# Layer 0 of the two-layer graph-attention kernel: the place of the softmax scaling of h in the vector engine's trip, and the order of work in the tensor engine's trip

A Trainium2 kernel in raw Bass, reviewed for correctness before it was run.

## The reference

~~~python
import numpy as np
import jax
import jax.numpy as jnp
def _softmax(x, axis=-1):
    return jax.nn.softmax(x, axis=axis)
def _gelu(x):
    return jax.nn.gelu(x, approximate=True)
def _silu(x):
    return jax.nn.silu(x)
def _sigmoid(x):
    return jax.nn.sigmoid(x)
def _layernorm(x, axis=-1, eps=1e-05):
    m = jnp.mean(x, axis=axis, keepdims=True)
    v = jnp.var(x, axis=axis, keepdims=True)
    return (x - m) / jnp.sqrt(v + eps)
def _scatter_add(tgt, idx, src, axis=0):
    return tgt.at[idx].add(src)
def _segment_sum(src, seg, n):
    return jax.ops.segment_sum(src, seg, n)
kernel_name = 'mk_adj_preln_d2_adj_r2_98bc9c'
def setup_inputs(seed: int=0):
    np.random.seed(seed)
    _w = jnp.asarray
    def _rec_inputs():
        import jax
        import jax.numpy as jnp
        _gk = jax.random.key(seed)
        x = -0.0002928 + 1 * jax.random.normal(jax.random.fold_in(_gk, 1), (16, 512, 128), jnp.float32)
        _w = (1.0 + jnp.arange(512, dtype=jnp.float32)) ** (-0.5)
        _w = _w / _w.mean()
        _pij = jnp.clip(0.0078125 * _w[:, None] * _w[None, :], 0.0, 1.0)
        _a = jax.random.uniform(jax.random.fold_in(_gk, 2), (16, 512, 512)) < _pij
        adj = _a.astype(jnp.int32)
        return (x, adj)
    x, adj = _rec_inputs()
    def _L0_gnn_setup():
        import jax, jax.numpy as jnp
        import numpy as np
        ALPHA = 0.2
        NEG_BIG = -9000000000000000.0
        key = jax.random.key(seed)
        k1, k2, k3, k4 = jax.random.split(key, 4)
        bs, N, Fin, Fout = (4, 2048, 128, 128)
        inp = jax.random.normal(k1, (bs, N, Fin), dtype=jnp.float32)
        adj = jax.random.randint(k2, (bs, N, N), 0, 2, dtype=jnp.int32)
        W = jax.random.normal(k3, (Fin, Fout), dtype=jnp.float32) * (1.414 / np.sqrt(Fin))
        a = jax.random.normal(k4, (2 * Fout, 1), dtype=jnp.float32) * 0.1
        return {'input': inp, 'adj': adj, 'W': W, 'a': a}
    _L0_gnn_all = _L0_gnn_setup()
    _L0_gnn_in = {k: v for k, v in _L0_gnn_all.items() if k in ('W', 'a')}
    del _L0_gnn_all
    def _L1_gnn_setup():
        import jax, jax.numpy as jnp
        import numpy as np
        B, S, D = (64, 256, 128)
        def _leaky(x):
            return jnp.where(x >= 0, x, 0.2 * x)
        key = jax.random.key(seed)
        k = jax.random.split(key, 6)
        stdv = 1.0 / np.sqrt(D)
        return {'hidden': jax.random.normal(k[0], (B, S, D), dtype=jnp.float32), 'adj': jax.random.randint(k[1], (B, S, S), 0, 5, dtype=jnp.int32), 'a0': jax.random.uniform(k[2], (D, 1), jnp.float32, -stdv, stdv), 'a1': jax.random.uniform(k[3], (D, 1), jnp.float32, -stdv, stdv), 'a2': jax.random.uniform(k[4], (D, 1), jnp.float32, -stdv, stdv), 'a3': jax.random.uniform(k[5], (D, 1), jnp.float32, -stdv, stdv), 'bias': jnp.zeros((D,), dtype=jnp.float32)}
    _L1_gnn_all = _L1_gnn_setup()
    _L1_gnn_in = {k: v for k, v in _L1_gnn_all.items() if k in ('a0', 'a1', 'a2', 'a3', 'bias')}
    del _L1_gnn_all
    return {'x': x, 'adj': adj, 'L0_gnn_W': _L0_gnn_in['W'], 'L0_gnn_a': _L0_gnn_in['a'], 'L1_gnn_a0': _L1_gnn_in['a0'], 'L1_gnn_a1': _L1_gnn_in['a1'], 'L1_gnn_a2': _L1_gnn_in['a2'], 'L1_gnn_a3': _L1_gnn_in['a3'], 'L1_gnn_bias': _L1_gnn_in['bias']}
def reference(x, adj, L0_gnn_W, L0_gnn_a, L1_gnn_a0, L1_gnn_a1, L1_gnn_a2, L1_gnn_a3, L1_gnn_bias):
    import jax
    import jax.numpy as jnp
    def _L0_gnn_ref(input, adj, W, a):
        import jax, jax.numpy as jnp
        import numpy as np
        ALPHA = 0.2
        NEG_BIG = -9000000000000000.0
        h = jnp.matmul(input, W)
        Fout = W.shape[1]
        a1 = a[:Fout, 0]
        a2 = a[Fout:, 0]
        f1 = jnp.einsum('bnf,f->bn', h, a1)
        f2 = jnp.einsum('bnf,f->bn', h, a2)
        e = jax.nn.leaky_relu(f1[:, :, None] + f2[:, None, :], negative_slope=ALPHA)
        logits = jnp.where(adj > 0, e, NEG_BIG)
        attention = jax.nn.softmax(logits, axis=1)
        h_prime = jnp.matmul(attention, h)
        return jax.nn.elu(h_prime)
    def _L1_gnn_ref(hidden, adj, a0, a1, a2, a3, bias):
        import jax, jax.numpy as jnp
        import numpy as np
        B, S, D = (64, 256, 128)
        def _leaky(x):
            return jnp.where(x >= 0, x, 0.2 * x)
        h = hidden
        def e_of(a):
            return _leaky(jnp.einsum('bid,bjd->bij', h * a[:, 0], h))
        e0, e1, e2, e3 = (e_of(a0), e_of(a1), e_of(a2), e_of(a3))
        neg_inf = jnp.float32(-jnp.finfo(e0.dtype).max)
        alpha = jnp.where(adj == 1, e0, neg_inf)
        alpha = jnp.where(adj == 2, e1, alpha)
        alpha = jnp.where(adj == 3, e2, alpha)
        alpha = jnp.where(adj == 4, e3, alpha)
        alpha = jax.nn.sigmoid(alpha)
        return jnp.einsum('bij,bjd->bid', alpha, h) + bias
    h = jnp.maximum(_layernorm(x, axis=-1), 0.0)
    x = x + _L0_gnn_ref(h, adj, L0_gnn_W, L0_gnn_a)
    h = jnp.maximum(_layernorm(x, axis=-1), 0.0)
    x = x + _L1_gnn_ref(h, adj, L1_gnn_a0, L1_gnn_a1, L1_gnn_a2, L1_gnn_a3, L1_gnn_bias)
    return x
_drawn_inputs = setup_inputs
def setup_inputs(seed=0):
    import zlib
    import numpy as np
    out = dict(_drawn_inputs(seed))
    spreads = {'L1_gnn_bias': (0.0, 0.1)}
    factors = {}
    for name, (base, spread) in spreads.items():
        noise = np.random.default_rng([zlib.crc32(name.encode()), seed]).standard_normal(out[name].shape)
        drawn = base * np.exp(spread * noise) if base else spread * noise
        out[name] = jnp.asarray(drawn.astype(out[name].dtype))
    for name, factor in factors.items():
        out[name] = (out[name] * factor).astype(out[name].dtype)
    return out
~~~

## The kernel before

This version passed the check below.

~~~python
from contextlib import ExitStack
import concourse.bass as bass
from concourse import mybir
P = 128
ALU = mybir.AluOpType
ACT = mybir.ActivationFunctionType
F32 = mybir.dt.float32
BF16 = mybir.dt.bfloat16
I32 = mybir.dt.int32
F32R = mybir.dt.float32r
AX = mybir.AxisListType
SLOPE = 0.2
EPS = 1e-5
BIG = float(2 ** 55)
def at_least(value):
    return max(value, 0) if isinstance(value, int) else value
class Batch:
    def __init__(self, i, k):
        self.inside = i is not None
        self.n = k if i is None else 2 * i + k
        self.q = k % 2
        self.half = k // 2 if i is None else i + k // 2
def build(nc, x, adj, W, a, a0, a1, a2, a3, bias, out):
    B, N, D = x.shape
    C = N // P
    STAT = 6
    assert N == 4 * P and D == P and B % 2 == 0
    x_rows = x.rearrange("b (p c) d -> p b c d", c=C)
    adj_rows = adj.rearrange("b (p c) j -> p b c j", c=C)
    out_rows = out.rearrange("b (p c) d -> p b c d", c=C)
    with ExitStack() as ctx:
        def sb(name, shape, dt=F32):
            return ctx.enter_context(nc.sbuf_tensor(name, shape, dt))
        def sem(name):
            return ctx.enter_context(nc.semaphore(name))
        rows = sb("rows", [P, B, C, D])
        codes = sb("codes", [P, B, C, N], BF16)
        excess = sb("excess", [P, B])
        W_wide = sb("W_wide", [P, D + 1])
        WT = sb("WT", [P, P])
        a_cols = sb("a_cols", [P, 2])
        wa1_twice = sb("wa1_twice", [P, 64])
        ones = sb("ones", [P, 1])
        ones_r = sb("ones_r", [64, P], F32R)
        gate = sb("gate", [P, 4])
        bias_col = sb("bias_col", [P, 1])
        ident = sb("ident", [P, P])
        ident_bf = sb("ident_bf", [P, P], BF16)
        minus_one = sb("minus_one", [P, 1])
        minus_half = sb("minus_half", [P, C])
        odd = sb("odd", [P, 1])
        flag = sb("flag", [1, 1], I32)
        stats = sb("stats", [P, C, STAT])
        mean_var = sb("mean_var", [P, 2, C, 2])
        var_eps = sb("var_eps", [P, 2, C])
        rstd = sb("rstd", [P, 2, C])
        xn = sb("xn", [P, 2, C, D])
        pen = sb("pen", [P, 2, C, N], BF16)
        h2 = sb("h2", [P, 2, C, D])
        hT = sb("hT", [P, 2, N])
        ahT = sb("ahT", [P, 2, N])
        h_parts = sb("h_parts", [P, 2, 2, N], F32R)
        ah_parts = sb("ah_parts", [P, 2, 2, N], F32R)
        f1_parts = sb("f1_parts", [64, N], F32R)
        f2_x4 = sb("f2_x4", [P, C])
        top = sb("top", [P, C])
        neg_top = sb("neg_top", [P, C])
        total = sb("total", [P, C])
        inv_total = sb("inv_total", [P, C])
        logit = sb("logit", [P, 2, C, N])
        prob = sb("prob", [P, 2, C, N])
        hn = sb("hn", [P, C, D])
        oexp = sb("oexp", [P, N])
        orelu = sb("orelu", [P, N])
        u = sb("u", [P, N])
        y = sb("y", [P, N])
        res = sb("res", [P, 2, C, D])
        ps = ctx.enter_context(nc.psum_tensor("ps", [P, 8, 512], F32))
        S_BANK, H_BANK, T_BANK, F_BANK, O_BANK, H3_BANK, OT_BANK = 0, 2, 4, 5, 6, 7, 7
        psT, psF, psO, psOT = (ps[:, n, :] for n in (T_BANK, F_BANK, O_BANK, OT_BANK))
        psT_rows, psOT_rows = (t.rearrange("p (c d) -> p c d", c=C) for t in (psT, psOT))
        H_WIDE = D + 1
        assert (C - 1) * H_WIDE <= 512 and 2 * H_WIDE <= 512
        def h_most(b):
            return ps[:, H_BANK + b.q, 0:(C - 1) * H_WIDE].rearrange("p (c e) -> p c e", c=C - 1)
        def h_last(b):
            return ps[:, H3_BANK, b.q * H_WIDE:(b.q + 1) * H_WIDE]
        dve_tick, pool_tick, sp_tick, act_tick = (sem(n) for n in ("dve_tick", "pool_tick", "sp_tick", "act_tick"))
        weights_in = sem("weights_in")
        params_in = sem("params_in")
        consts = sem("consts")
        wa1_clear = sem("wa1_clear")
        WT_ps = sem("WT_ps")
        WT_sb = sem("WT_sb")
        wa_ps = sem("wa_ps")
        wide_sb = sem("wide_sb")
        x_in = [sem(f"x_in{q}") for q in range(2)]
        adj_in = [sem(f"adj_in{q}") for q in range(2)]
        bn0, mv0, ve0, rstd0, xn0 = (sem(n) for n in ("bn0", "mv0", "ve0", "rstd0", "xn0"))
        xT0, hT0, f1_ps, f1_high, f1_sb, f2_sb, h_ps = (sem(n) for n in (
            "xT0", "hT0", "f1_ps", "f1_high", "f1_sb", "f2_sb", "h_ps"))
        pen0 = sem("pen0")
        s_ps, relu0, leaky0, top_sb = (sem(n) for n in ("s_ps", "relu0", "leaky0", "top_sb"))
        prob0, inv_sb, hn_sb = (sem(n) for n in ("prob0", "inv_sb", "hn_sb"))
        o_ps0, elu_parts, capped, u_sb, oT0, rows0 = (sem(n) for n in (
            "o_ps0", "elu_parts", "capped", "u_sb", "oT0", "rows0"))
        watched, odd_sb, flag_ps = sem("watched"), sem("odd_sb"), sem("flag_ps")
        bn1, mv1, ve1, rstd1, xn1, h2_sb, pen1 = (sem(n) for n in (
            "bn1", "mv1", "ve1", "rstd1", "xn1", "h2_sb", "pen1"))
        xT1, h_high, h_low, ahT1, ah_high, ah_low = (sem(n) for n in (
            "xT1", "h_high", "h_low", "ahT1", "ah_high", "ah_low"))
        e_ps, relu1, leaky1, prob1 = (sem(n) for n in ("e_ps", "relu1", "leaky1", "prob1"))
        o_ps1, y_sb, oT1, res_sb = (sem(n) for n in ("o_ps1", "y_sb", "oT1", "res_sb"))
        stored = [sem(f"stored{q}") for q in range(2)]
        flag_sb = sem("flag_sb")
        g_turn, g_adj, g_bn, g_mv, g_ve, g_rstd, g_xn, g_h2 = (sem(n) for n in (
            "g_turn", "g_adj", "g_bn", "g_mv", "g_ve", "g_rstd", "g_xn", "g_h2"))
        g_xT, g_hT, g_pen, g_ahT, g_e, g_relu, g_leaky, g_prob = (sem(n) for n in (
            "g_xT", "g_hT", "g_pen", "g_ahT", "g_e", "g_relu", "g_leaky", "g_prob"))
        g_o, g_y, g_oT, g_res, g_stored = (sem(n) for n in ("g_o", "g_y", "g_oT", "g_res", "g_stored"))
        g_codes, g_pens = codes[:, 0, :, :], [codes[:, 1 + k, :, :] for k in range(4)]
        block = ctx.enter_context(nc.Block())
        LEAD, TAIL = 2, 2
        FIRST, LAST = 4, B - LEAD
        def steps(eng, layer0, layer1, change):
            for t in range(-LEAD, FIRST):
                layer0(None, t)
            with eng.Fori(FIRST // 2, LAST // 2) as i:
                for s in range(2):
                    layer0(i, s)
            layer0(None, LAST)
            change()
            for t in range(2, FIRST):
                layer1(None, t)
            with eng.Fori(FIRST // 2, LAST // 2) as i:
                for s in range(2):
                    layer1(i, s)
            for t in range(LAST, B + TAIL):
                layer1(None, t)
        def is_start(b):
            return isinstance(b.n, int) and b.n < 2
        def ahead(i, t):
            return (0, Batch(i, t + LEAD)) if has(i, t + LEAD) else (1, Batch(None, t + LEAD - B))
        def ahead1(i, t):
            return has(i, t + LEAD) and not is_start(Batch(i, t + LEAD))
        def has(i, k):
            return i is not None or 0 <= k < B
        def back_rows(b):
            return psOT_rows if isinstance(b.n, int) and b.n >= B - 2 else psT_rows
        def batch_rows(n):
            return rows[:, n, :, :] if isinstance(n, int) else rows[:, bass.ds(n, 1), :, :].rearrange("p b c d -> p (b c) d")
        def batch_codes(n):
            return codes[:, n, :, :] if isinstance(n, int) else codes[:, bass.ds(n, 1), :, :].rearrange("p b c j -> p (b c) j")
        def dram_batch(t, n):
            return t[:, n, :, :] if isinstance(n, int) else t[:, bass.ds(n, 1), :, :].rearrange("p b c d -> p (b c) d")
        WEIGHTS, PARAMS = 3, 5
        KINDS = 4
        @block.sync
        def _(sp):
            def load_x(b):
                sp.dma_start(batch_rows(b.n), dram_batch(x_rows, b.n)).then_inc(x_in[b.q], 16)
            def store(b):
                sp.wait_ge(res_sb, b.n + 1)
                sp.sem_inc(sp_tick, 1)
                sp.dma_start(dram_batch(out_rows, b.n), res[:, b.q, :, :]).then_inc(stored[b.q], 16)
            for q in range(2):
                load_x(Batch(None, q))
            with nc.allow_non_contiguous_dma(reason="one number to a partition, once"):
                for k, g in enumerate((a0, a1, a2, a3)):
                    sp.dma_start(gate[:, k:k + 1], g).then_inc(params_in, 16)
                sp.dma_start(bias_col[:, :], bias.rearrange("(d o) -> d o", o=1)).then_inc(params_in, 16)
            with sp.Fori(1, B // 2) as i:
                for q in range(2):
                    sp.wait_ge(x_in[q], 16 * i)
                    sp.sem_inc(sp_tick, 1)
                    load_x(Batch(i, q))
            for q in range(2):
                store(Batch(None, q))
            with sp.Fori(1, B // 2) as i:
                for q in range(2):
                    sp.wait_ge(stored[q], 16 * i)
                    sp.sem_inc(sp_tick, 1)
                    store(Batch(i, q))
            for q in range(2):
                sp.wait_ge(stored[q], 16 * (B // 2))
            sp.wait_ge(flag_sb, 1)
            with sp.If(sp.value_load(flag[0:1, 0:1], min_val=0, max_val=1) > 0):
                sp.sem_inc(g_turn, 1)
                with sp.Fori(0, B) as n:
                    sp.wait_ge(g_res, n + 1)
                    sp.sem_inc(sp_tick, 1)
                    sp.dma_start(dram_batch(out_rows, n), res[:, 0, :, :]).then_inc(g_stored, 16)
                    sp.wait_ge(g_stored, 16 * n + 16)
                    sp.sem_inc(g_turn, 1)
            sp.end_ifs()
        @block.gpsimd
        def _(pool):
            nc.gpsimd.memset(wa1_twice[:, :], 0.0).then_inc(wa1_clear, 1)
            nc.gpsimd.memset(ones[:, :], 1.0).then_inc(consts, 1)
            nc.gpsimd.memset(ones_r[:, :].bitcast(F32), 1.0).then_inc(consts, 1)
            nc.gpsimd.memset(minus_one[:, :], -1.0).then_inc(consts, 1)
            nc.gpsimd.memset(minus_half[:, :], -0.5).then_inc(consts, 1)
            nc.gpsimd.memset(ident[:, :], 0.0).then_inc(consts, 1)
            nc.gpsimd.memset(ident_bf[:, :], 0.0).then_inc(consts, 1)
            pool.wait_ge(consts, 6)
            for t in (ident, ident_bf):
                nc.gpsimd.affine_select(out=t[:, :], in_=t[:, :], compare_op=ALU.not_equal, fill=1.0, base=0,
                                        pattern=[[-1, P]], channel_multiplier=1).then_inc(consts, 1)
            def load_adj(b):
                pool.wait_ge(adj_in[b.q], 16 * b.half)
                pool.dma_start(batch_codes(b.n), dram_batch(adj_rows, b.n)).then_inc(adj_in[b.q], 16)
            def deviation(b, mv, ve, rs):
                pool.wait_ge(mv, b.n + 1)
                pool.sem_inc(pool_tick, 1)
                nc.gpsimd.tensor_scalar(var_eps[:, b.q, :], mean_var[:, b.q, :, 1], EPS, None,
                                        ALU.add).then_inc(ve, 1)
                pool.wait_ge(ve, b.n + 1)
                nc.gpsimd.tensor_tensor(rstd[:, b.q, :], var_eps[:, b.q, :], minus_half[:, :],
                                        ALU.pow).then_inc(rs, 1)
            def layer0(i, t):
                if has(i, t - 2):
                    b = Batch(i, t - 2)
                    pool.wait_ge(elu_parts, b.n + 1)
                    pool.wait_ge(oT0, b.n)
                    pool.sem_inc(pool_tick, 1)
                    nc.gpsimd.tensor_scalar(oexp[:, :], oexp[:, :], 1.0, None, ALU.min).then_inc(capped, 1)
                    pool.wait_ge(capped, b.n + 1)
                    nc.gpsimd.tensor_tensor(u[:, :], oexp[:, :], orelu[:, :], ALU.add).then_inc(u_sb, 1)
                if t < B:
                    layer, b = ahead(i, t)
                    if layer == 0:
                        load_adj(b)
                    deviation(b, (mv0, mv1)[layer], (ve0, ve1)[layer], (rstd0, rstd1)[layer])
            def layer1(i, t):
                if ahead1(i, t):
                    deviation(Batch(i, t + 2), mv1, ve1, rstd1)
                if has(i, t + 1):
                    b = Batch(i, t + 1)
                    pool.wait_ge(ahT1, b.n + 1)
                    pool.wait_ge(e_ps, at_least(2 * (b.n - 1)))
                    pool.sem_inc(pool_tick, 1)
                    nc.gpsimd.tensor_copy(ah_parts[:, b.q, 0, :], ahT[:, b.q, :]).then_inc(ah_high, 1)
                    pool.wait_ge(ah_high, b.n + 1)
                    nc.gpsimd.tensor_tensor(ah_parts[:, b.q, 1, :], ahT[:, b.q, :], ah_parts[:, b.q, 0, :].bitcast(F32),
                                            ALU.subtract).then_inc(ah_low, 1)
            def change():
                layer0(None, B - 1)
                layer0(None, B)
                layer1(None, -1)
                layer1(None, 0)
                layer0(None, B + 1)
                layer1(None, 1)
            steps(pool, layer0, layer1, change)
            pool.wait_ge(flag_sb, 1)
            with pool.If(pool.value_load(flag[0:1, 0:1], min_val=0, max_val=1) > 0):
                with pool.Fori(0, B) as n:
                    pool.wait_ge(g_turn, n + 1)
                    pool.sem_inc(pool_tick, 1)
                    pool.dma_start(g_codes, dram_batch(adj_rows, n)).then_inc(g_adj, 16)
                    pool.wait_ge(g_mv, n + 1)
                    pool.sem_inc(pool_tick, 1)
                    nc.gpsimd.tensor_scalar(var_eps[:, 0, :], mean_var[:, 0, :, 1], EPS, None, ALU.add).then_inc(g_ve, 1)
                    pool.wait_ge(g_ve, n + 1)
                    nc.gpsimd.tensor_tensor(rstd[:, 0, :], var_eps[:, 0, :], minus_half[:, :], ALU.pow).then_inc(g_rstd, 1)
            pool.end_ifs()
        @block.vector
        def _(dve):
            def moments(layer, b):
                if layer == 0:
                    dve.wait_ge(x_in[b.q], 16 * (b.half + 1))
                else:
                    dve.wait_ge(rows0, b.n + 1)
                dve.wait_ge((mv0, mv1)[layer], b.n)
                if layer == 1 and is_start(b):
                    dve.wait_ge(mv0, B)
                dve.sem_inc(dve_tick, 1)
                for c in range(C):
                    last = nc.vector.bn_stats(stats[:, c, :], batch_rows(b.n)[:, c, :])
                last.then_inc((bn0, bn1)[layer], 1)
            def merge(layer, b):
                dve.wait_ge((xn0, xn1)[layer], at_least(b.n - 1))
                if layer == 1 and is_start(b):
                    dve.wait_ge(xn0, B)
                dve.wait_ge((bn0, bn1)[layer], b.n + 1)
                dve.sem_inc(dve_tick, 1)
                for c in range(C):
                    last = nc.vector.bn_aggr(mean_var[:, b.q, c, :], stats[:, c, :])
                last.then_inc((mv0, mv1)[layer], 1)
            def normalise(layer, b):
                dve.wait_ge((xT0, xT1)[layer], at_least(b.n - 1))
                if layer == 1:
                    dve.wait_ge(h2_sb, at_least(b.n - 1))
                    if is_start(b):
                        dve.wait_ge(xT0, B)
                dve.wait_ge((rstd0, rstd1)[layer], b.n + 1)
                for c in range(C):
                    last = nc.vector.tensor_scalar(xn[:, b.q, c, :], batch_rows(b.n)[:, c, :], mean_var[:, b.q, c, 0:1],
                                                   rstd[:, b.q, c:c + 1], ALU.subtract, ALU.mult)
                last.then_inc((xn0, xn1)[layer], 1)
            def penalty(b, compare, value, done):
                nc.vector.tensor_scalar(pen[:, b.q, :, :], batch_codes(b.n), value, -BIG, compare,
                                        ALU.mult).then_inc(done, 1)
            def weights():
                dve.wait_ge(WT_ps, 1)
                nc.vector.tensor_copy(WT[:, :], psT[:, 0:P]).then_inc(WT_sb, 1)
                dve.wait_ge(wa_ps, 1)
                dve.wait_ge(wa1_clear, 1)
                for column in (0, 32):
                    nc.vector.tensor_copy(wa1_twice[:, column:column + 1], psF[:, 0:1]).then_inc(wide_sb, 1)
                nc.vector.tensor_copy(W_wide[:, D:D + 1], psF[:, 1:2]).then_inc(wide_sb, 1)
            def scale_h(i, t):
                if has(i, t - 1):
                    b = Batch(i, t - 1)
                    dve.wait_ge(prob0, C * (b.n + 1))
                    nc.vector.reciprocal(inv_total[:, :], total[:, :]).then_inc(inv_sb, 1)
                    dve.wait_ge(inv_sb, b.n + 1)
                    dve.wait_ge(h_ps, b.n + 1)
                    dve.wait_ge(o_ps0, b.n)
                    nc.vector.tensor_tensor(hn[:, 0:C - 1, :], h_most(b)[:, :, 0:D],
                                            inv_total[:, 0:C - 1].unsqueeze(2).to_broadcast([P, C - 1, D]), ALU.mult)
                    nc.vector.tensor_scalar(hn[:, C - 1, :], h_last(b)[:, 0:D], inv_total[:, C - 1:C], None,
                                            ALU.mult).then_inc(hn_sb, 1)
            def finish0(i, t):
                if has(i, t - 2):
                    b = Batch(i, t - 2)
                    dve.wait_ge(oT0, b.n + 1)
                    nc.vector.scalar_tensor_tensor(batch_rows(b.n), back_rows(b), -1.0, batch_rows(b.n),
                                                   ALU.add, ALU.add).then_inc(rows0, 1)
            def scores(i, t):
                for c in range(C):
                    if has(i, t):
                        b = Batch(i, t)
                        if c == 0:
                            dve.wait_ge(prob0, C * b.n)
                        dve.wait_ge(relu0, C * b.n + c + 1)
                        dve.sem_inc(dve_tick, 1)
                        nc.vector.tensor_tensor_reduce(logit[:, b.q, c, :], ps[:, S_BANK + c % 2, :],
                                                       logit[:, b.q, c, :], -SLOPE, 3.0e38, ALU.add, ALU.min,
                                                       neg_top[:, c:c + 1]).then_inc(leaky0, 1)
                    if c == 1:
                        moments(*ahead(i, t))
                    if c == 2:
                        merge(*ahead(i, t))
            def layer0(i, t):
                scale_h(i, t)
                scores(i, t)
                if i is None and t == -LEAD:
                    weights()
                if has(i, t + 1):
                    b = Batch(i, t + 1)
                    dve.wait_ge(adj_in[b.q], 16 * (b.half + 1))
                    dve.wait_ge(s_ps, at_least(C * (b.n - 1)))
                    penalty(b, ALU.is_le, 0.0, pen0)
                    dve.wait_ge(f1_high, b.n + 1)
                    nc.vector.tensor_tensor(f1_parts[32:64, :], psF[32:64, :], f1_parts[32:64, :].bitcast(F32),
                                            ALU.subtract).then_inc(f1_sb, 1)
                normalise(*ahead(i, t))
                finish0(i, t)
                if has(i, t + 1):
                    b = Batch(i, t + 1)
                    dve.wait_ge(h_ps, b.n + 1)
                    dve.wait_ge(relu0, C * b.n)
                    nc.vector.tensor_scalar(f2_x4[:, 0:C - 1], h_most(b)[:, :, D], 4.0, None, ALU.mult)
                    nc.vector.tensor_scalar(f2_x4[:, C - 1:C], h_last(b)[:, D:D + 1], 4.0, None,
                                            ALU.mult).then_inc(f2_sb, 1)
            def leaky_sum(b, pair):
                two = slice(2 * pair, 2 * pair + 2)
                dve.wait_ge(relu1, 2 * b.n + pair + 1)
                nc.vector.tensor_tensor(logit[:, b.q, two, :], ps[:, S_BANK + 2 * pair:S_BANK + 2 * pair + 2, :],
                                        logit[:, b.q, two, :], ALU.add).then_inc(leaky1, 1)
            def layer1(i, t):
                if ahead1(i, t):
                    moments(1, Batch(i, t + 2))
                    merge(1, Batch(i, t + 2))
                if has(i, t + 1):
                    b = Batch(i, t + 1)
                    dve.wait_ge(h_high, b.n + 1)
                    dve.wait_ge(ah_low, at_least(b.n - 1))
                    nc.vector.tensor_scalar(ahT[:, b.q, :], psT, 0.0, gate[:, 0:1], ALU.max, ALU.mult).then_inc(ahT1, 1)
                    dve.wait_ge(e_ps, at_least(2 * (b.n - 1)))
                    nc.vector.scalar_tensor_tensor(h_parts[:, b.q, 1, :], psT, 0.0,
                                                   h_parts[:, b.q, 0, :].bitcast(F32), ALU.max,
                                                   ALU.subtract).then_inc(h_low, 1)
                if has(i, t):
                    leaky_sum(Batch(i, t), 0)
                if has(i, t + 1):
                    b = Batch(i, t + 1)
                    if is_start(b):
                        dve.wait_ge(s_ps, C * B)
                    dve.wait_ge(adj_in[b.q], 16 * (b.half + 1))
                    penalty(b, ALU.not_equal, 1.0, pen1)
                if has(i, t):
                    b = Batch(i, t)
                    dve.wait_ge(xn1, b.n + 1)
                    dve.wait_ge(o_ps1, at_least(b.n - 1))
                    nc.vector.tensor_scalar(h2[:, b.q, :, :], xn[:, b.q, :, :], 0.0, None, ALU.max).then_inc(h2_sb, 1)
                if ahead1(i, t):
                    normalise(1, Batch(i, t + 2))
                if has(i, t):
                    leaky_sum(Batch(i, t), 1)
                if has(i, t - 2):
                    b = Batch(i, t - 2)
                    dve.wait_ge(oT1, b.n + 1)
                    dve.wait_ge(stored[b.q], 16 * b.half)
                    nc.vector.tensor_tensor(res[:, b.q, :, :], psOT_rows, batch_rows(b.n), ALU.add).then_inc(res_sb, 1)
            def change():
                scale_h(None, B - 1)
                scores(None, B - 1)
                finish0(None, B - 1)
                scale_h(None, B)
                normalise(1, Batch(None, 1))
                dve.wait_ge(params_in, 16 * PARAMS)
                layer1(None, -1)
                layer1(None, 0)
                finish0(None, B)
                layer1(None, 1)
                finish0(None, B + 1)
            steps(dve, layer0, layer1, change)
            dve.wait_ge(watched, B)
            nc.vector.tensor_reduce(odd[:, :], excess[:, :], AX.X, ALU.max).then_inc(odd_sb, 1)
            dve.wait_ge(flag_ps, 1)
            nc.vector.tensor_scalar(flag[:, :], psF[0:1, 0:1], 0.0, None, ALU.is_gt).then_inc(flag_sb, 1)
            dve.wait_ge(flag_sb, 1)
            with dve.If(dve.value_load(flag[0:1, 0:1], min_val=0, max_val=1) > 0):
                with dve.Fori(0, B) as n:
                    dve.wait_ge(g_turn, n + 1)
                    for c in range(C):
                        last = nc.vector.bn_stats(stats[:, c, :], batch_rows(n)[:, c, :])
                    last.then_inc(g_bn, 1)
                    dve.wait_ge(g_bn, n + 1)
                    dve.sem_inc(dve_tick, 1)
                    for c in range(C):
                        last = nc.vector.bn_aggr(mean_var[:, 0, c, :], stats[:, c, :])
                    last.then_inc(g_mv, 1)
                    dve.wait_ge(g_rstd, n + 1)
                    for c in range(C):
                        last = nc.vector.tensor_scalar(xn[:, 0, c, :], batch_rows(n)[:, c, :], mean_var[:, 0, c, 0:1],
                                                       rstd[:, 0, c:c + 1], ALU.subtract, ALU.mult)
                    last.then_inc(g_xn, 1)
                    dve.wait_ge(g_xn, n + 1)
                    nc.vector.tensor_scalar(h2[:, 0, :, :], xn[:, 0, :, :], 0.0, None, ALU.max).then_inc(g_h2, 1)
                    dve.wait_ge(g_adj, 16 * n + 16)
                    for k in range(KINDS):
                        last = nc.vector.tensor_scalar(g_pens[k], g_codes, float(k + 1), -BIG, ALU.not_equal, ALU.mult)
                    last.then_inc(g_pen, 1)
                    dve.wait_ge(g_hT, n + 1)
                    for k in range(KINDS):
                        nc.vector.tensor_scalar(ahT[:, 0, :], psT, 0.0, gate[:, k:k + 1], ALU.max,
                                                ALU.mult).then_inc(g_ahT, 1)
                        dve.wait_ge(g_relu, KINDS * n + k + 1)
                        nc.vector.tensor_tensor(logit[:, 0, :, :], ps[:, S_BANK:S_BANK + C, :], logit[:, 0, :, :],
                                                ALU.add).then_inc(g_leaky, 1)
                    dve.wait_ge(g_oT, n + 1)
                    nc.vector.tensor_tensor(res[:, 0, :, :], psOT_rows, batch_rows(n), ALU.add).then_inc(g_res, 1)
            dve.end_ifs()
        @block.scalar
        def _(act):
            def exponentials(b, c):
                act.wait_ge(leaky0, C * b.n + c + 1)
                if c == 0:
                    act.wait_ge(hn_sb, b.n)
                    act.wait_ge(o_ps0, at_least(b.n - 1))
                nc.scalar.activation(prob[:, b.q, c, :], logit[:, b.q, c, :], ACT.Exp, bias=neg_top[:, c:c + 1],
                                     scale=-1.0, accum_out=total[:, c:c + 1]).then_inc(prob0, 1)
            def layer0(i, t):
                for c in range(C):
                    if has(i, t):
                        b = Batch(i, t)
                        if c == 0:
                            act.wait_ge(f2_sb, b.n + 1)
                            act.wait_ge(prob0, at_least(C * (b.n - 1)))
                        act.wait_ge(s_ps, C * b.n + c + 1)
                        nc.scalar.activation(logit[:, b.q, c, :], ps[:, S_BANK + c % 2, :], ACT.Relu,
                                             bias=f2_x4[:, c:c + 1], scale=4.0).then_inc(relu0, 1)
                    if c == 1 and has(i, t + 1):
                        b = Batch(i, t + 1)
                        act.wait_ge(xT0, b.n + 1)
                        act.wait_ge(h_ps, b.n)
                        nc.scalar.activation(hT[:, 0, :], psT, ACT.Relu).then_inc(hT0, 1)
                    if c == 1 and has(i, t):
                        exponentials(Batch(i, t), 0)
                if has(i, t + 1):
                    b = Batch(i, t + 1)
                    act.wait_ge(f1_ps, b.n + 1)
                    act.wait_ge(s_ps, C * b.n)
                    nc.scalar.activation(f1_parts[:, :], psF[0:64, :], ACT.Copy).then_inc(f1_high, 1)
                if has(i, t):
                    for c in range(1, C):
                        exponentials(Batch(i, t), c)
                if has(i, t - 1):
                    b = Batch(i, t - 1)
                    act.wait_ge(o_ps0, b.n + 1)
                    act.wait_ge(u_sb, b.n)
                    nc.scalar.activation(oexp[:, :], psO, ACT.Exp)
                    nc.scalar.activation(orelu[:, :], psO, ACT.Relu).then_inc(elu_parts, 1)
            def layer1(i, t):
                if has(i, t + 1):
                    b = Batch(i, t + 1)
                    act.wait_ge(xT1, b.n + 1)
                    act.wait_ge(e_ps, at_least(2 * (b.n - 1)))
                    nc.scalar.activation(h_parts[:, b.q, 0, :], psT, ACT.Relu).then_inc(h_high, 1)
                if has(i, t):
                    b = Batch(i, t)
                    if is_start(b):
                        act.wait_ge(prob0, C * B)
                        act.wait_ge(o_ps0, B)
                    for pair in range(2):
                        act.wait_ge(prob1, at_least(2 * (b.n - 2) + pair + 1))
                        act.wait_ge(e_ps, 2 * b.n + pair + 1)
                        nc.scalar.activation(logit[:, b.q, 2 * pair:2 * pair + 2, :],
                                             ps[:, S_BANK + 2 * pair:S_BANK + 2 * pair + 2, :], ACT.Relu,
                                             scale=4.0).then_inc(relu1, 1)
                    for pair in range(2):
                        if pair == 1:
                            act.wait_ge(pen1, b.n + 1)
                            act.sem_inc(act_tick, 1)
                            nc.scalar.activation(batch_codes(b.n), batch_codes(b.n), ACT.Relu, bias=minus_one[:, 0:1],
                                                 accum_out=excess[:, b.n:b.n + 1] if isinstance(b.n, int) else
                                                 excess[:, bass.ds(b.n, 1)]).then_inc(watched, 1)
                        act.wait_ge(leaky1, 2 * b.n + pair + 1)
                        act.wait_ge(o_ps1, at_least(b.n - 1))
                        nc.scalar.activation(prob[:, b.q, 2 * pair:2 * pair + 2, :],
                                             logit[:, b.q, 2 * pair:2 * pair + 2, :], ACT.Sigmoid,
                                             scale=SLOPE).then_inc(prob1, 1)
                if has(i, t - 1):
                    b = Batch(i, t - 1)
                    act.wait_ge(o_ps1, b.n + 1)
                    act.wait_ge(oT1, b.n)
                    nc.scalar.activation(y[:, :], psO, ACT.Identity, bias=bias_col[:, 0:1]).then_inc(y_sb, 1)
            with nc.allow_non_contiguous_dma(reason="one number to a partition, once"):
                act.dma_start(W_wide[:, 0:D], W).then_inc(weights_in, 16)
                for k in range(2):
                    act.dma_start(a_cols[:, k:k + 1], a[k * D:(k + 1) * D, :]).then_inc(weights_in, 16)
            act.wait_ge(consts, 8)
            nc.scalar.activation(y[:, 0:1], ones[:, :], ACT.Exp).then_inc(act_tick, 1)
            def change():
                layer0(None, B - 1)
                act.wait_ge(params_in, 16 * PARAMS)
                layer1(None, -1)
                layer0(None, B)
                layer1(None, 0)
                layer1(None, 1)
            steps(act, layer0, layer1, change)
            act.wait_ge(flag_sb, 1)
            with act.If(act.value_load(flag[0:1, 0:1], min_val=0, max_val=1) > 0):
                with act.Fori(0, B) as n:
                    act.wait_ge(g_xT, n + 1)
                    nc.scalar.activation(hT[:, 0, :], psT, ACT.Relu).then_inc(g_hT, 1)
                    for k in range(KINDS):
                        act.wait_ge(g_e, KINDS * n + k + 1)
                        nc.scalar.activation(logit[:, 0, :, :], ps[:, S_BANK:S_BANK + C, :], ACT.Relu,
                                             scale=4.0).then_inc(g_relu, 1)
                        act.wait_ge(g_leaky, KINDS * n + k + 1)
                        nc.scalar.activation(prob[:, k % 2, :, :], logit[:, 0, :, :], ACT.Sigmoid,
                                             scale=SLOPE).then_inc(g_prob, 1)
                    act.wait_ge(g_o, n + 1)
                    nc.scalar.activation(y[:, :], psO, ACT.Identity, bias=bias_col[:, 0:1]).then_inc(g_y, 1)
            act.end_ifs()
        @block.tensor
        def _(pe):
            pe.wait_ge(weights_in, 16 * WEIGHTS)
            pe.wait_ge(consts, 8)
            nc.tensor.transpose(psT[:, 0:P], W_wide[:, 0:D], ident[:, :]).then_inc(WT_ps, 1)
            pe.wait_ge(WT_sb, 1)
            nc.tensor.matmul(psF[:, 0:2], WT[:, :], a_cols[:, :], start=True, stop=True).then_inc(wa_ps, 1)
            pe.wait_ge(wide_sb, 3)
            def xn_flat(q):
                return xn[:, q, :, :].rearrange("p c d -> p (c d)")
            def transpose_rows(dst, src, done):
                for c in range(C):
                    last = nc.tensor.transpose(dst[:, c * P:(c + 1) * P], src[:, c * P:(c + 1) * P], ident[:, :])
                last.then_inc(done, 1)
            def penalise(bank, penalty, cj):
                for ci in range(C):
                    last = nc.tensor.matmul(ps[:, bank, ci * P:(ci + 1) * P],
                                            penalty[:, ci, cj:N:C], ident_bf[:, :],
                                            start=False, stop=ci == C - 1, skip_group_check=True)
                return last
            def arguments(b, c):
                bank = S_BANK + c % 2
                if c == 0:
                    pe.wait_ge(f1_sb, b.n + 1)
                    pe.wait_ge(pen0, b.n + 1)
                pe.wait_ge(leaky0, at_least(C * b.n + c - 1))
                nc.tensor.matmul(ps[:, bank, :], ones_r[:, :], f1_parts[:, :], start=True, stop=False,
                                 skip_group_check=True)
                penalise(bank, pen[:, b.q, :, :], c).then_inc(s_ps, 1)
            def weigh(b, c):
                if c == 0:
                    pe.wait_ge(hn_sb, b.n + 1)
                    pe.wait_ge(elu_parts, b.n)
                last = nc.tensor.matmul(psO, hn[:, c, :], prob[:, b.q, c, :], start=(c == 0), stop=(c == C - 1),
                                        skip_group_check=True)
                if c == C - 1:
                    last.then_inc(o_ps0, 1)
            def layer0(i, t):
                now, ahead, behind, last_one = has(i, t), has(i, t + 1), has(i, t - 1), has(i, t - 2)
                if now:
                    arguments(Batch(i, t), 0)
                    arguments(Batch(i, t), 1)
                if ahead:
                    b = Batch(i, t + 1)
                    pe.wait_ge(xn0, b.n + 1)
                    pe.wait_ge(rows0, at_least(b.n - 3))
                    transpose_rows(psT, xn_flat(b.q), xT0)
                if behind:
                    weigh(Batch(i, t - 1), 0)
                if now:
                    arguments(Batch(i, t), 2)
                    arguments(Batch(i, t), 3)
                if ahead:
                    b = Batch(i, t + 1)
                    pe.wait_ge(hT0, b.n + 1)
                    pe.wait_ge(f1_sb, b.n)
                    nc.tensor.matmul(psF[0:64, :], wa1_twice[:, :], hT[:, 0, :], start=True, stop=True).then_inc(f1_ps, 1)
                if behind:
                    for c in range(1, C):
                        weigh(Batch(i, t - 1), c)
                if last_one:
                    b = Batch(i, t - 2)
                    if back_rows(b) is psOT_rows:
                        pe.wait_ge(hn_sb, B)
                    pe.wait_ge(u_sb, b.n + 1)
                    pe.wait_ge(rows0, b.n)
                    transpose_rows(back_rows(b).rearrange("p c d -> p (c d)"), u, oT0)
                if ahead:
                    b = Batch(i, t + 1)
                    pe.wait_ge(hn_sb, at_least(b.n - 1))
                    for c in range(C):
                        last = nc.tensor.matmul(h_most(b)[:, c, :] if c < C - 1 else h_last(b),
                                                hT[:, 0, c * P:(c + 1) * P], W_wide[:, :], start=True, stop=True)
                    last.then_inc(h_ps, 1)
            def products(b, pair):
                if pair == 0:
                    if is_start(b):
                        pe.wait_ge(leaky0, C * B)
                        pe.wait_ge(hn_sb, B)
                    pe.wait_ge(h_low, b.n + 1)
                    pe.wait_ge(ah_low, b.n + 1)
                    pe.wait_ge(pen1, b.n + 1)
                pe.wait_ge(leaky1, at_least(2 * b.n + pair - 1))
                for c in (2 * pair, 2 * pair + 1):
                    for left, right in ((0, 0), (0, 1), (1, 0)):
                        nc.tensor.matmul(ps[:, S_BANK + c, :], ah_parts[:, b.q, left, c * P:(c + 1) * P],
                                         h_parts[:, b.q, right, :], start=(left == right == 0), stop=False,
                                         skip_group_check=True)
                    last = penalise(S_BANK + c, pen[:, b.q, :, :], c)
                last.then_inc(e_ps, 1)
            def layer1(i, t):
                if has(i, t + 1):
                    b = Batch(i, t + 1)
                    if is_start(b):
                        pe.wait_ge(rows0, B - 2)
                    pe.wait_ge(xn1, b.n + 1)
                    pe.wait_ge(h_low, b.n)
                    transpose_rows(psT, xn_flat(b.q), xT1)
                if has(i, t):
                    products(Batch(i, t), 0)
                    products(Batch(i, t), 1)
                if has(i, t - 2):
                    b = Batch(i, t - 2)
                    if is_start(b):
                        pe.wait_ge(rows0, B)
                    pe.wait_ge(y_sb, b.n + 1)
                    pe.wait_ge(res_sb, b.n)
                    transpose_rows(psOT, y, oT1)
                if has(i, t - 1):
                    b = Batch(i, t - 1)
                    if is_start(b):
                        pe.wait_ge(elu_parts, B)
                    pe.wait_ge(h2_sb, b.n + 1)
                    pe.wait_ge(prob1, 2 * (b.n + 1))
                    pe.wait_ge(y_sb, b.n)
                    for c in range(C):
                        last = nc.tensor.matmul(psO, h2[:, b.q, c, :], prob[:, b.q, c, :], start=(c == 0),
                                                stop=(c == C - 1))
                    last.then_inc(o_ps1, 1)
            def change():
                layer0(None, B - 1)
                layer1(None, -1)
                layer0(None, B)
                layer1(None, 0)
                layer1(None, 1)
                layer0(None, B + 1)
            steps(pe, layer0, layer1, change)
            pe.wait_ge(odd_sb, 1)
            nc.tensor.matmul(psF[0:1, 0:1], odd[:, :], ones[:, :], start=True, stop=True).then_inc(flag_ps, 1)
            pe.wait_ge(flag_sb, 1)
            with pe.If(pe.value_load(flag[0:1, 0:1], min_val=0, max_val=1) > 0):
                with pe.Fori(0, B) as n:
                    pe.wait_ge(g_xn, n + 1)
                    transpose_rows(psT, xn_flat(0), g_xT)
                    pe.wait_ge(g_pen, n + 1)
                    pe.wait_ge(g_h2, n + 1)
                    for k in range(KINDS):
                        pe.wait_ge(g_ahT, KINDS * n + k + 1)
                        for c in range(C):
                            nc.tensor.matmul(ps[:, S_BANK + c, :], ahT[:, 0, c * P:(c + 1) * P], hT[:, 0, :],
                                             start=True, stop=False, skip_group_check=True)
                            last = penalise(S_BANK + c, g_pens[k], c)
                        last.then_inc(g_e, 1)
                        pe.wait_ge(g_prob, KINDS * n + k + 1)
                        for c in range(C):
                            last = nc.tensor.matmul(psO, h2[:, 0, c, :], prob[:, k % 2, c, :], start=(k == c == 0),
                                                    stop=(k == KINDS - 1 and c == C - 1), skip_group_check=True)
                    last.then_inc(g_o, 1)
                    pe.wait_ge(g_y, n + 1)
                    transpose_rows(psOT, y, g_oT)
            pe.end_ifs()
_INS = ['x', 'adj', 'L0_gnn_W', 'L0_gnn_a', 'L1_gnn_a0', 'L1_gnn_a1', 'L1_gnn_a2', 'L1_gnn_a3', 'L1_gnn_bias']
_OUTS = [((16, 512, 128), 'float32')]
def kernel(**inputs):
    import numpy as _np
    import concourse.bacc as _bacc
    from concourse import mybir as _mybir
    from concourse.bass_utils import run_bass_kernel_spmd as _run
    nc = _bacc.Bacc("TRN2", target_bir_lowering=False, num_devices=1)
    arrays, args = {}, []
    for name in _INS:
        a = _np.ascontiguousarray(inputs[name])
        arrays[f"in_{name}_dram"] = a
        args.append(nc.dram_tensor(f"in_{name}_dram", a.shape, _mybir.dt.from_np(a.dtype), kind="ExternalInput").ap())
    for i, (shape, dtype) in enumerate(_OUTS):
        dt = _mybir.dt.from_np(_np.dtype(dtype))
        args.append(nc.dram_tensor(f"out_{i}_dram", shape, dt, kind="ExternalOutput").ap())
    build(nc, *args)
    r = _run(nc, [arrays], core_ids=[0])
    got = tuple(r.results[0][f"out_{i}_dram"] for i in range(len(_OUTS)))
    return got[0]
~~~

## The change

The change shortens the wait between one batch's softmax and its weighted sum in layer 0. The vector engine now scales h by the reciprocal row totals at the end of the batch's own trip, not at the start of the next trip, and the residual add in `finish0` moves behind the `f2_x4` work. With `hn` ready earlier, the tensor engine can start `weigh(..., 0)` before it transposes the next normalised batch. The transition code in `change()` drops the scaling call that the last regular trip now makes.

~~~diff
--- before.py
+++ after.py
@@ -341,9 +341,8 @@
                         moments(*ahead(i, t))
                     if c == 2:
                         merge(*ahead(i, t))
             def layer0(i, t):
-                scale_h(i, t)
                 scores(i, t)
                 if i is None and t == -LEAD:
                     weights()
                 if has(i, t + 1):
@@ -354,16 +353,17 @@
                     dve.wait_ge(f1_high, b.n + 1)
                     nc.vector.tensor_tensor(f1_parts[32:64, :], psF[32:64, :], f1_parts[32:64, :].bitcast(F32),
                                             ALU.subtract).then_inc(f1_sb, 1)
                 normalise(*ahead(i, t))
-                finish0(i, t)
+                scale_h(i, t + 1)
                 if has(i, t + 1):
                     b = Batch(i, t + 1)
                     dve.wait_ge(h_ps, b.n + 1)
                     dve.wait_ge(relu0, C * b.n)
                     nc.vector.tensor_scalar(f2_x4[:, 0:C - 1], h_most(b)[:, :, D], 4.0, None, ALU.mult)
                     nc.vector.tensor_scalar(f2_x4[:, C - 1:C], h_last(b)[:, D:D + 1], 4.0, None,
                                             ALU.mult).then_inc(f2_sb, 1)
+                finish0(i, t)
             def leaky_sum(b, pair):
                 two = slice(2 * pair, 2 * pair + 2)
                 dve.wait_ge(relu1, 2 * b.n + pair + 1)
                 nc.vector.tensor_tensor(logit[:, b.q, two, :], ps[:, S_BANK + 2 * pair:S_BANK + 2 * pair + 2, :],
@@ -403,9 +403,8 @@
                     dve.wait_ge(oT1, b.n + 1)
                     dve.wait_ge(stored[b.q], 16 * b.half)
                     nc.vector.tensor_tensor(res[:, b.q, :, :], psOT_rows, batch_rows(b.n), ALU.add).then_inc(res_sb, 1)
             def change():
-                scale_h(None, B - 1)
                 scores(None, B - 1)
                 finish0(None, B - 1)
                 scale_h(None, B)
                 normalise(1, Batch(None, 1))
@@ -597,15 +596,15 @@
                 now, ahead, behind, last_one = has(i, t), has(i, t + 1), has(i, t - 1), has(i, t - 2)
                 if now:
                     arguments(Batch(i, t), 0)
                     arguments(Batch(i, t), 1)
+                if behind:
+                    weigh(Batch(i, t - 1), 0)
                 if ahead:
                     b = Batch(i, t + 1)
                     pe.wait_ge(xn0, b.n + 1)
                     pe.wait_ge(rows0, at_least(b.n - 3))
                     transpose_rows(psT, xn_flat(b.q), xT0)
-                if behind:
-                    weigh(Batch(i, t - 1), 0)
                 if now:
                     arguments(Batch(i, t), 2)
                     arguments(Batch(i, t), 3)
                 if ahead:
~~~

## The check

The check is the build for the chip, then a run in the instruction-level simulator with its race detector on. The run must end, and the outputs must be finite and agree with the reference within bounds. The ways it can end:

A. it passes
B. a data race: two accesses to the same memory (SBUF, PSUM or DRAM) that nothing orders, a PSUM bank conflict among them
C. a semaphore race: a wait that different increments can meet, or an increment or clear that is not ordered with a wait and can change what the wait sees
D. deadlock or hang: instructions wait on each other for ever, whether the build finds the cycle, the simulator stops, or the run times out
E. NaN or inf turns up in an output or on the way
F. wrong values: finite, but they differ from the reference by more than the check allows
G. a read of memory that was never written or still holds another tile's data, or an access out of bounds
H. the build refuses the kernel: no space, an operand or instruction that the hardware rules do not allow, or a check of the builder such as low-precision accumulation
I. the chip stops the program with an error

## The review, before the run

**PSUM bank 7 (`H3_BANK`), the place of least trust.** `h_last(b)` lies in bank 7 at columns `b.q * 129`, so the last h block of even and odd batches shares one bank. PE writes it on all 128 partitions. DVE reads it in `scale_h` and for `f2_x4`.

Before the change, `scale_h` for batch t ran at the start of DVE trip t+1. That was after `dve.wait_ge(h_ps, b.n + 1)` for batch t+1 in the f2 block, so PE had finished `h_last(t+1)`. The next write, h(t+2), waited for `hn_sb >= t+1`. Every bank 7 read was fenced on both sides.

Now `scale_h(i, t + 1)` runs in trip t, ahead of that f2 wait. For batch t it waits for:
- `prob0 >= 4(t+1)`
- `inv_sb >= t+1`
- `h_ps >= t+1`, which covers only h(t)
- `o_ps0 >= t`

In PE trip t, h(t+1) waits for `hn_sb >= at_least(b.n - 1)`, which is t and covers scaling only through batch t-1. Its earlier waits do not help:
- `leaky0` reaches at most 4t+2, from `scores(t)`, before the read.
- `hT0 >= t+2` comes from ACT ahead of the last exponentials.
- `f1_sb >= t+1` comes from DVE trip t-1.
- `u_sb >= t-1` and `rows0 >= t-2` concern older batches.

In the other direction, `o_ps0 >= t` fires at the end of `weigh(t-1)`, before the h(t+1) matmuls.

So DVE's read of `h_last(t)` and PE's write of `h_last(t+1)` are unordered. The first pair is t=0: h(1) waits for `hn_sb >= 0`, while DVE reads h(0) after `prob0 >= 4`. The columns are disjoint (0–128 and 129–257), so values survive in a byte-level view. The bank and all four quadrants are the same, and the Trainium skill's "PSUM — Partial Sum Buffer" says a PE write and a VectorE read there collide even at disjoint columns. `h_most` is safe because it alternates banks 2 and 3.

**f2 reads against h(t+2).** `hn_sb >= t+1` no longer implies that f2 of t+1 is done. `arguments(t+1, 2)` waits for `leaky0 >= 4(t+1)+1`, which DVE produces after that f2. Safe.

**Counts.** `scale_h` now covers batches 0..14 from trips 0..14 and batch 15 from `scale_h(None, B)`. That gives 16 `hn_sb` and 16 `inv_sb`, as before. In the loop `Batch(i, s)` gives n = 4..13. Safe.

**Deadlock.** PE trip t now waits for `hn_sb >= t` before xT(t+1). That increment closes in DVE trip t-1, which needs only PE work through trip t-1. `scale_h` in trip t needs `weigh(t-1)`, which depends on `scores(t)`, earlier in DVE's trip, and on the f1 of batch t, from DVE trip t-1. f2 needs h(t+1), whose own wait is `hn_sb >= t`. `finish0(t)` needs `oT0 >= t-1`, which PE issues before h(t+1). At t=14, `normalise(1, 0)` waits for `xT0 >= 16`, which PE trip 14 supplies. No cycle.

**psT (bank 4).** xT(t+1) waits for `rows0 >= t-2`. The back transpose waits for `rows0 >= b.n` and follows `hT0`. Moving `finish0` after f2 keeps both explicit.

**psO (bank 6).** `weigh(…, 0)` still waits for `elu_parts >= b.n`. The transposes now between its accumulating matmuls write another bank. Safe.

**SBUF.** `hn` is fenced by `o_ps0 >= b.n`. `total` is fenced by ACT's `hn_sb` wait at c == 0, the reads of `inv_total` by `inv_sb` and its overwrite by `prob0 >= 4(t+1)`, which comes behind that same ACT wait, and `neg_top` by `prob0 >= C * b.n`. Safe.

**Bank 7 at the turn.** `back_rows` for batches 14 and 15 waits for `hn_sb >= B`. Safe.

**Numerics, shapes and operands** are unchanged. No read comes before its first write.

What remains uncertain is whether the detector judges PSUM by bank or by byte. The passing version orders every access by bank: the layer 1 `ahT` read of psT even waits for ACT's `h_high`.

A 24%, B 68%, C 2%, D 3%, E 0.5%, F 1%, G 0.5%, H 0.5%, I 0.5%

Forecast: B.

## The result

The version failed with a data race.

~~~text
PsumBankConflict: PSUM bank conflict (core 0): DVE READ(ps) and the earlier PE WRITE(ps) both use PSUM bank 7, partitions 0-31, and nothing orders them: the earlier instruction is PE instruction #40 and engine DVE is only synchronized with PE instructions through #36. Two engines may not access one 2048-byte PSUM bank within the same 32-partition quadrant at the same time, reads included and whether or not their bytes overlap (here partitions 0-127 on PE and 0-127 on DVE): the bank is one single-ported RAM per partition and the hardware does not arbitrate. On trn2 the NEFF runs to completion and NRT reports TRAINIUM_NC_ERROR_TYPE_PSUM_COLLISION (NRT_EXEC_COMPLETED_WITH_ERR, code 1004), a colliding read can return corrupted data and a colliding Activation or DVE write is mostly dropped; measured for every pairing of a PE write, an Activation read or write and a DVE read or write in one block, clean across quadrants and across banks. Order the two with a semaphore wait, or put them on different banks. (neuron-cc's scheduler fences such pairs, in a pass concourse does not run; Tile serializes the accesses to each PSUM bank.)
Prior Instruction I-2194 :  PE Matmult out=[dt.float32@ps_set+3713:[[4096, 128], [1, 129]]] in=[dt.float32@W_wide_set:[[129, 128], [1, 129]], dt.float32@hT_set+384:[[1024, 128], [1, 128]]] start_tensor_calc=True stop_tensor_calc=True tile_size=(128, 128) tile_position=(0, 0)  update:S[h_ps]++1
Current Instruction I-585 : DVE TensorScalarPtr out=[dt.float32@hn_set+384:[[512, 128], [1, 128]]] in=[dt.float32@ps_set+3584:[[4096, 128], [1, 128]], dt.float32@inv_total_set+3:[[4, 128], [1, 1]]] op0=AluOpType.mult reverse0=False op1=AluOpType.bypass reverse1=False apply_transpose=False is_tensor_scalar_addr=False is_scalar_tensor_tensor=False is_tensor_tensor_scan=False negate_second_output=False  update:S[hn_sb]++1
~~~

## Why

**The fault.** The diff moves `scale_h` so that batch t is scaled inside DVE trip t, at `scale_h(i, t + 1)`. That is ahead of the f2 block's `dve.wait_ge(h_ps, b.n + 1)`. `scale_h` reads `h_last(b)`, which lies in bank 7 for both parities: `ps[:, H3_BANK, b.q * H_WIDE:(b.q + 1) * H_WIDE]`. PE fills the other half of that bank for batch t+1 in the same trip; the one wait of that block is `pe.wait_ge(hn_sb, at_least(b.n - 1))`, and none of PE's earlier waits covers the scaling of batch t.

**The pair, counted out.** Bank 7 starts at element 7 × 512 = 3584.
- The PE write at `ps_set+3713` is 3584 + 129, the half for an odd batch. Its stationary operand, `hT_set+384`, is block c = 3.
- The DVE read at `ps_set+3584` is the half for an even batch. It goes to `hn_set+384` with `inv_total_set+3`, which is the last instruction of `scale_h`.

Count PE's transposes and matmuls from 1:
- set-up: 1–2;
- trip -1: transposes 3–6, the psF matmul 7, h(0) 8–11;
- trip 0: `arguments` 0 and 1 are 12–21, transposes 22–25, `arguments` 2 and 3 are 26–35, psF 36, h(1) 37–40.

So #40 is `h_last(1)`, and the reader is scaling batch 0 in trip 0.

DVE's newest knowledge of PE at that point is #36. It comes through ACT: `dve.wait_ge(f1_high, b.n + 1)` follows `act.wait_ge(f1_ps, b.n + 1)`. Inside `scale_h`, `h_ps >= 1` covers only h(0), through #11. In the other direction, PE's wait for batch 1 is `hn_sb >= 0`, which holds nothing back. The write and the read are therefore unordered, as the message says.

The passing version scaled batch 0 at the start of trip 1. The f2 wait of trip 0 had by then seen `h_ps >= 2`. The write of h(2) waited for `hn_sb >= 1`. Both sides were fenced.

**What has nothing to do with it.** In trip 0, `finish0` has no batch (t - 2 = -2) and `weigh` has none (t - 1 = -1). Moving either therefore plays no part in this pair. The call dropped from `change()` only keeps the count of scalings at 16.

**Repair (none is shown; not run).** In PE's h block, wait for the previous batch's scaling:

~~~python
pe.wait_ge(hn_sb, b.n)
~~~

h(t+1) is then written only after batch t is scaled. f2 of batch t+1 still waits for that write. h(t+2) would wait for the scaling of t+1, which DVE issues after that f2. Every bank 7 access in layer 0 is then ordered, so this cures the race and does not merely quiet the checker.

By reading, no cycle arises. Scaling batch t needs only PE work placed before h(t+1) in trip t: the score matmuls, psF, xT(t+1) and the end of `weigh` for t-1.

Another one-line repair (not run) is to put `scale_h(i, t + 1)` after the f2 block, which restores the old `h_ps` fence. Giving the two parities separate banks is not open in layer 0, which already uses banks 0 to 7.

**Not settled.** The run stopped at its first conflict, so nothing shows whether a later fault waits behind it. What either repair costs in time is not shown.

## On a chip

It could do harm on a chip: the Trainium skill's page on PSUM says that a TensorE write and a VectorE read on one bank and quadrant at the same time raise `PSUM_COLLISION` even at disjoint columns, and that colliding reads mostly return wrong data; the tool message gives code 1004, whether or not the bytes overlap, and says that a colliding read can return corrupted data. Whether these two instructions would overlap in time on a given chip run is not shown.

## The review in hindsight

The review named the fault and the letter. The deciding step was to list what `scale_h` waits for in its new place ("`h_ps >= t+1`, which covers only h(t)") and set that against PE's `hn_sb` wait, which covers scaling "only through batch t-1". It also picked the first pair, h(0) read against h(1) written, and the count of PE instructions confirms it.

Closing the indirect paths as well (`leaky0`, `hT0`, `f1_sb`, `u_sb`, `rows0`) turned a suspicion into a finding. The doubt it kept, whether the detector judges PSUM "by bank or by byte", is settled by the message: by bank and quadrant, "whether or not their bytes overlap". One support was wider than its evidence: "The passing version orders every access by bank" was illustrated by a single psT example, not checked throughout.

## What to carry to other kernels

When a PSUM read is moved earlier, list the waits it used to stand behind, including those that belonged to a neighbouring block, and find which one ordered it against the next write to the same bank. Double-buffering by columns inside one bank does not separate TensorE from a reader, because the conflict is per bank and 32-partition quadrant. Work the writer's wait out with real numbers for the first batches: a lag such as `at_least(b.n - 1)` may have been enough only because of where the reader stood.
